# A change to a kernel

A Trainium2 kernel in raw Bass. Each change is traced through the code before it is run; then its result is given, and at the end why.

## The inputs

The reference program's inputs, by name, type and shape:

~~~text
L0_attn_x: float32 [4, 512, 128]
L0_attn_emb_weight: float32 [32, 16]
L0_attn_qkv_w: float32 [3072, 128]
L0_attn_o_w: float32 [128, 1024]
L0_ffn_router_w: float32 [160, 128]
L0_ffn_expert_bias: float32 [160]
L0_ffn_w_gate: float32 [160, 64, 128]
L0_ffn_w_down: float32 [160, 128, 64]
L0_ffn_w_gate_shared: float32 [64, 128]
L0_ffn_w_down_shared: float32 [128, 64]
L0_c: float32 [4, 128]
L0_wmod: float32 [128, 768]
~~~

## The kernel

This version passes the check below. Parts that the changes do not touch are left out, as marked.

~~~python
import math
from contextlib import ExitStack
import numpy as np
import concourse.bass as bass
from concourse import mybir
from concourse.alu_op_type import AluOpType as ALU
F32 = mybir.dt.float32
F32R = mybir.dt.float32r
ACT = mybir.ActivationFunctionType
AX = mybir.AxisListType
P = 128
B, S, D = 4, 512, 128
H, HD = 16, 64
NBUCKET, MAXDIST = 32, 128
E, I, TOPK = 160, 64, 8
ROUTED = 2.5
LN_EPS, SUM_EPS = 1e-5, 1e-9
T = B * S
QT = S // P
NT = T // P
HPAIRS = H // 2
UNITS = 2 * QT
EPAIRS = E // 2
STRIP = 2 * S - P
QKV = 3 * H * HD
HIGH, LOW = 0, 1
PASSES = ((HIGH, HIGH), (HIGH, LOW), (LOW, HIGH))
BANK_PROJ, BANK_S, BANK_T, BANK_O, BANK_Y = 0, 2, 4, 6, 7
BANK_ACC, BANK_G = 0, 4
DEPTH = 4
HALF = T // 2
ROUND = 2 * DEPTH
LAG = 3
def adaln_block(nc, x, emb, qkv_t, o_t, router_t, expert_bias, gate_t_in, down_t, gate_shared_t,
                down_shared_t, c_t, wmod, bucket_onehot, identity, out):
    G = HPAIRS * UNITS
    PAIR_STACKED = 4 * 16
    STACKED = PAIR_STACKED * HPAIRS // 2
    bias_rows = nc.dram_tensor("bias_rows", [H, 2 * S], F32, kind="Internal").ap()
    comb_rows = nc.dram_tensor("comb_rows", [EPAIRS, 2, T], F32, kind="Internal").ap()
    ctx = ExitStack()
    with ctx:
        def sb(name, shape, dt=F32):
            return ctx.enter_context(nc.sbuf_tensor(name, shape, dt))
        def sem(name):
            return ctx.enter_context(nc.semaphore(name))
        ps = ctx.enter_context(nc.psum_tensor("ps", [P, 8, 512], F32))
# ... lines 48 to 50 left out
        woT = sb("woT", [P, HPAIRS, D])
# ... lines 52 to 54 left out
        PT = sb("PT", [P, 2, 2 * QT * S])
# ... lines 56 to 61 left out
        kLow = (k_low[:, :, :], hT[:, 0, :, :])
        v_sb = sb("v_sb", [P, 2, QT, 4 * HD])
        prob = sb("prob", [P, UNITS, S])
        oT = sb("oT", [P, 2, S])
        yT = sb("yT", [P, S])
        nmax = sb("nmax", [P, UNITS])
        rsum = sb("rsum", [P, UNITS])
        rinv = sb("rinv", [P, UNITS])
        modT = sb("modT", [P, 6, B])
        gate_t = sb("gate_t", [P, 2, B])
        cT = sb("cT", [P, B])
# ... lines 73 to 80 left out
        ebias = sb("ebias", [P, 2])
        values = v_sb[:, :, :, :].rearrange("p a t n -> p (a t n)")
        onehot = work[0:NBUCKET, 0:2 * S]
        row_sb = work[0:H, 2 * S:4 * S]
        xn = work[:, 2048:4096].rearrange("p (n d) -> p n d", d=D)
        qkv_in = work[:, 4096:4096 + QKV]
        h_full = (prob[:, 0, :], work[:, 4096 + QKV:4096 + QKV + S], work[:, 4096 + QKV + S:8192],
                  prob[:, UNITS - 1, :])
        wmod_sb = strips[:, 0:6 * D]
        emb_sb = strips[0:NBUCKET, 6 * D:6 * D + H]
# ... lines 91 to 93 left out
        top8 = work[:, 6656:6784].rearrange("p (n k) -> p n k", k=TOPK)
        tsum = sb("tsum", [P, 2, NT])
        comb = strips[:, 0:NT * E].rearrange("p (n e) -> p n e", e=E)
        probsT = strips[:, NT * E:NT * E + T]
        probsT2 = strips[0:E - P, NT * E + T:NT * E + 2 * T]
        cb = strips[:, 0:DEPTH * T].rearrange("p (r t) -> p r t", r=DEPTH)
        combT = strips[:, 8192:8192 + T]
        combT2 = strips[0:E - P, 10240:10240 + T]
        w_in = strips[:, 12288:12288 + DEPTH * 2 * P].rearrange("p (r n) -> p r n", r=DEPTH)
        wT_flat = wT[:, :, :].rearrange("p a n -> p (a n)")
        w_parts = wT_flat[:, 0:DEPTH * 4 * P].rearrange("p (r m n) -> p r m n", r=DEPTH, m=2)
        silu = values.rearrange("p (a n) -> p a n", a=2)
        weighted = work[:, 0:4 * HALF].rearrange("p (a n) -> p a n", n=HALF)
        h_high = stack[:, :, :, :, :].rearrange("p a b c s -> p (a b c s)").rearrange("p (a n) -> p a n", n=HALF)
        h_low = wT_flat[:, 2 * HALF:6 * HALF].rearrange("p (a n) -> p a n", n=HALF)
        hw = prob[:, 0:B, :]
        ld = {n: sem("ld_" + n) for n in ("ident", "c", "wmod", "emb", "onehot", "x0", "x", "qkv0", "qkv1", "ow",
                                          "small", "row", "hcur") + tuple(
            f"strips{n}" for n in range(HPAIRS))}
        sil_done, mod_mm = sem("sil_done"), sem("mod_mm")
        row_mm, row_out = sem("row_mm"), sem("row_out")
        grp_mm, grp_high, grp_used = sem("grp_mm"), sem("grp_high"), sem("grp_used")
        var_done, std_done, xn_done, full_done = sem("var_done"), sem("std_done"), sem("xn_done"), sem("full_done")
        dve_step, s_stats = sem("dve_step"), sem("new_stats")
        w_high, w_split = sem("w_high"), sem("w_split")
        s_qk, s_qkh, s_qkl = sem("qk_projected"), sem("qk_high"), sem("qk_low")
        s_stack = [[sem("stack_even0"), sem("stack_even1")], [sem("stack_odd0"), sem("stack_odd1")]]
        s_s, s_ttr, s_exp, s_t = sem("scores"), sem("biased"), sem("exped"), sem("transposed")
        s_ca, s_cd = sem("copied_by_act"), sem("copied_by_dve")
        s_v, s_vc, s_pv = sem("v_projected"), sem("v_copied"), sem("pv_done")
        s_rinv, s_prob, s_o = sem("sums_inverted"), sem("normalised"), sem("o_copied")
        s_ymm, s_yg, s_ytr, s_x2 = sem("y_added"), sem("y_gated"), sem("y_transposed"), sem("x_updated")
        s_comb_late, s_first_rows = sem("combine_late"), sem("first_rows_loaded")
        s_back, s_kept = sem("probs_transposed"), sem("top_kept")
        s_lg, s_sig, s_comb, s_ctr, s_cev, s_cst = (sem("logits"), sem("sigmoid"), sem("combine"),
                                                    sem("comb_transposed"), sem("comb_copied"), sem("comb_stored"))
        s_sg, s_ss, s_sd = sem("shared_gate"), sem("shared_silu"), sem("shared_down")
        s_wi = [sem(f"weights_loaded{r}") for r in range(DEPTH)]
        s_cb = [sem(f"rows_loaded{r}") for r in range(DEPTH)]
        s_wh, s_w = sem("weights_high"), sem("weights_split")
        s_g, s_silu, s_mul, s_d = sem("gated"), sem("silu_done"), sem("weighted"), sem("down_done")
        s_hh, s_hl = sem("weighted_high"), sem("weighted_low")
        s_z, s_ztr, s_fin, s_out = sem("z_done"), sem("z_transposed"), sem("final"), sem("stored")
        QKV_STEPS = (0, 2, 4, 1, 3, 5)
        FIRST_ORDER = (0, 3, 1, 2)
        FIRST_BANKS = (BANK_S, BANK_O, BANK_Y, BANK_T + 1)
        X2_AHEAD = 1
        def copied(b, g):
            return (s_ca if g % 2 == 0 else s_cd), b * (G // 2) + (g // 2 + 1)
        def copy_unit(copy, n, u):
            head, qt = divmod(u, QT)
            dst = PT[:, n % 2, head * QT * S:(head + 1) * QT * S].rearrange("p (k s) -> p k s", s=S)
            return copy(dst[:, :, qt * P:(qt + 1) * P],
                        ps[:, BANK_T + u % 2, :].rearrange("p (k s) -> p k s", s=P))
        LOGITS = (BANK_PROJ, BANK_S, BANK_PROJ, BANK_S)
        PROBS = (BANK_O, BANK_T, BANK_O, BANK_T)
        COMBS = (BANK_S, BANK_S, BANK_O, BANK_T)
        apart = sem("apart")
        block = ctx.enter_context(nc.Block())
        @block.sync
        def _(sp):
            def load_x(batches, name):
                sp.dma_start(x_all[:, batches, :].rearrange("p b (t d) -> p b t d", d=D),
                             x[batches].rearrange("b (t p) d -> p b t d", p=P)).then_inc(ld[name], 16)
            def load_qkv(part):
                sp.dma_start(qkv_in.rearrange("p (n c) -> p n c", n=3)[:, :, part * 512:(part + 1) * 512],
                             qkv_t.rearrange("p (n c) -> p n c", n=3)[:, :, part * 512:(part + 1) * 512]
                             ).then_inc(ld[f"qkv{part}"], 16)
            load_x(slice(0, 1), "x0")
            sp.dma_start(emb_sb, emb).then_inc(ld["emb"], 16)
            sp.dma_start(onehot, bucket_onehot).then_inc(ld["onehot"], 16)
# ... lines 165 to 167 left out
            load_qkv(0)
            load_x(slice(1, B), "x")
            sp.wait_ge(row_out, 2)
            sp.dma_start(bias_rows, row_sb).then_inc(ld["row"], 16)
            sp.wait_ge(ld["row"], 16)
            sp.wait_ge(mod_mm, 1)
            def load_strips(n):
                src = bass.AP(bias_rows.tensor, 2 * n * 2 * S, [[1, P], [2 * S, 2], [1, STRIP]])
                sp.dma_start(strip3[:, 2 * n:2 * n + 2, :], src).then_inc(ld[f"strips{n}"], 16)
            load_strips(0)
            load_qkv(1)
            def stack_pair(b, n):
                par = n % 2
                if n >= 2:
                    sp.wait_ge(s_s, b * G + UNITS * (n - 1))
                    sp.sem_inc(apart, 1)
                projected = b * HPAIRS + (n + 1)
                halves = ((0, slice(0, HD), slice(HD, P)), (1, slice(HD, P), slice(0, HD)))
                sp.wait_ge(s_qkh, projected)
                sp.sem_inc(apart, 1)
                for head, own, _ in halves:
                    sp.dma_start(stack[own, par, head, :, :].bitcast(F32),
                                 qkH[own, :, :].bitcast(F32)).then_inc(s_stack[par][head], 16)
                sp.wait_ge(s_qkl, projected)
                sp.sem_inc(apart, 1)
                for head, own, other in halves:
                    sp.dma_start(stack[other, par, head, :, :].bitcast(F32),
                                 qk[own, 0:4:3, :].bitcast(F32)).then_inc(s_stack[par][head], 16)
                    sp.dma_start(kLow[par][own, head, :].bitcast(F32),
                                 qkL[own, 1, :].bitcast(F32)).then_inc(s_stack[par][head], 16)
                    sp.dma_start(kLow[par][other, head, :].bitcast(F32),
                                 qkL[own, 1, :].bitcast(F32)).then_inc(s_stack[par][head], 16)
            stack_pair(0, 0)
            load_strips(1)
            stack_pair(0, 1)
            load_strips(2)
            sp.dma_start(woT[:, :, :], o_t.rearrange("(n p) d -> p n d", p=P)).then_inc(ld["ow"], 16)
            stack_pair(0, 2)
            load_strips(3)
# ... lines 207 to 225 left out
            def load_weights(i, r):
                at = i * (DEPTH * P) + r * P
                sp.dma_start(w_in[:, r, 0:P], gate_t_in[:, bass.ds(at, P)]).then_inc(s_wi[r], 16)
                sp.dma_start(w_in[:, r, P:2 * P], down_t[bass.ds(at, P), :]).then_inc(s_wi[r], 16)
            def load_rows(i, r, tokens=slice(0, T), loaded=None):
                for half in range(2):
                    row = comb_rows[bass.ds(i * DEPTH + r, 1), half, tokens]
                    sp.dma_start(cb[half * I:(half + 1) * I, r, tokens], row.broadcast_to(
                        [I, tokens.stop - tokens.start])).then_inc(loaded or s_cb[r], 16)
# ... lines 235 to 261 left out
            sp.wait_ge(s_out, 16 * B)
        @block.tensor
        def _(pe):
            pe.wait_ge(ld["emb"], 16)
            pe.wait_ge(ld["onehot"], 16)
            for half in range(2):
                nc.tensor.matmul(ps[0:H, BANK_PROJ + half, :], emb_sb, onehot[:, half * 512:(half + 1) * 512],
                                 start=True, stop=True).then_inc(row_mm, 1)
            pe.wait_ge(sil_done, 1)
            pe.wait_ge(ld["wmod"], 16)
            for j in range(6):
                last = nc.tensor.matmul(ps[:, BANK_O, j * B:(j + 1) * B], wmod_sb[:, j * D:(j + 1) * D], cS[:, :],
                                        start=True, stop=True)
            last.then_inc(mod_mm, 1)
            pe.wait_ge(ld["ident"], 16)
            def transpose_first(b):
                pe.wait_ge(xn_done, b + 1)
                for t in range(QT):
                    last = nc.tensor.transpose(ps[:, FIRST_BANKS[b], t * P:(t + 1) * P], xn[:, QT * b + t, :],
                                               ident[:, :])
                last.then_inc(grp_mm, 1)
            def project_qk(b, n):
# ... lines 284 to 288 left out
                if n >= 2:
                    pe.wait_ge(s_vc, b * HPAIRS + n)
                for part in range(2):
                    for k, (a, m) in enumerate(PASSES):
                        last = nc.tensor.matmul(ps[:, BANK_PROJ + part, :],
                                                wT[:, a, part * H * HD + hp * P:part * H * HD + (hp + 1) * P],
                                                hcur[:, m, :], start=k == 0, stop=k == 2)
                last.then_inc(s_qk, 1)
            def project_v(b, i):
                half, hp = i % 2, 2 * (i // 2) % HPAIRS
                pe.wait_ge(s_qkl, b * HPAIRS + max(i + 1, 2))
                for t in (2 * half, 2 * half + 1):
                    for k, (a, m) in enumerate(PASSES):
                        last = nc.tensor.matmul(
                            ps[:, BANK_PROJ + half, (t % 2) * 256:(t % 2 + 1) * 256],
                            hcur[:, a, t * P:(t + 1) * P],
                            wT[:, m, 2 * H * HD + hp * P:2 * H * HD + (hp + 2) * P],
                            start=k == 0, stop=k == 2)
                last.then_inc(s_v, 1)
            def scores(b, n, u):
                head, qt = divmod(u, QT)
                par, g = n % 2, n * UNITS + u
                if qt == 0:
                    pe.wait_ge(s_stack[par][head], b * STACKED + PAIR_STACKED * (n // 2 + 1))
                if g >= 2:
                    pe.wait_ge(s_ttr, b * G + (g - 1))
                nc.tensor.matmul(ps[:, BANK_S + g % 2, :], stack[:, par, head, 0, qt * P:(qt + 1) * P],
                                 stack[:, par, head, 1, :], start=True, stop=False)
                nc.tensor.matmul(ps[:, BANK_S + g % 2, :], stack[:, par, head, 0, qt * P:(qt + 1) * P],
                                 kLow[par][:, head, :], start=False, stop=True).then_inc(s_s, 1)
            def transpose_probs(b, n, u):
                g = UNITS * n + u
                pe.wait_ge(s_prob, b * G + (g + 1))
                if g >= 2:
                    pe.wait_ge(*copied(b, g - 2))
                for kb in range(QT):
                    last = nc.tensor.transpose(ps[:, BANK_T + u % 2, kb * P:(kb + 1) * P],
                                               prob[:, u, kb * P:(kb + 1) * P], ident[:, :])
                last.then_inc(s_t, 1)
            def attend(b, n, kb):
                if kb == 0:
                    for unit in (UNITS - 2, UNITS - 1):
                        pe.wait_ge(*copied(b, UNITS * n + unit))
                    pe.wait_ge(s_vc, b * HPAIRS + (2 * (n // 2) + 2))
                    if n >= 1:
                        pe.wait_ge(s_o, b * HPAIRS + n)
                for head in range(2):
                    last = nc.tensor.matmul(
                        ps[head * HD:(head + 1) * HD, BANK_O, :],
                        v_sb[:, (n // 2) % 2, kb, (n % 2) * P + head * HD:(n % 2) * P + (head + 1) * HD],
                        PT[:, n % 2, (head * QT + kb) * S:(head * QT + kb + 1) * S],
                        start=kb == 0, stop=kb == QT - 1, skip_group_check=True)
                if kb == QT - 1:
                    last.then_inc(s_pv, 1)
            def project_out(b, n):
                hp = n % HPAIRS
                pe.wait_ge(s_o, b * HPAIRS + (n + 1))
                if hp == 0:
                    pe.wait_ge(s_x2, b + (n // HPAIRS + X2_AHEAD))
                nc.tensor.matmul(ps[:, BANK_Y, :], woT[:, hp, :], oT[:, n % 2, :], start=hp == 0,
                                 stop=hp == HPAIRS - 1, skip_group_check=True).then_inc(s_ymm, 1)
            def transpose_y(b):
                pe.wait_ge(s_yg, b + 1)
                for t in range(QT):
                    last = nc.tensor.transpose(ps[:, BANK_Y, t * P:(t + 1) * P], yT[:, t * P:(t + 1) * P], ident[:, :])
                last.then_inc(s_ytr, 1)
            def pair(b, n, final=False):
                scores(b, n, 0)
                scores(b, n, 1)
                if n >= 2:
                    attend(b, n - 2, 2)
                    attend(b, n - 2, 3)
                if n == 0:
                    project_qk(b, 1)
                if n >= 1:
                    transpose_probs(b, n - 1, 4)
                    transpose_probs(b, n - 1, 5)
                scores(b, n, 2)
                scores(b, n, 3)
                if n == 0:
                    pe.wait_ge(w_split, 3)
                    project_v(b, 0)
                if not (final and n >= HPAIRS - 1):
                    project_v(b, n + 1)
                if n >= 2:
                    project_out(b, n - 2)
                if n >= 1:
                    transpose_probs(b, n - 1, 6)
                    transpose_probs(b, n - 1, 7)
                scores(b, n, 4)
                scores(b, n, 5)
                if n >= 1:
                    attend(b, n - 1, 0)
                    attend(b, n - 1, 1)
                transpose_probs(b, n, 0)
                transpose_probs(b, n, 1)
                scores(b, n, 6)
                scores(b, n, 7)
                if n == HPAIRS + 1:
                    transpose_y(b)
                if not (final and n >= HPAIRS - 2):
                    project_qk(b, n + 2)
                transpose_probs(b, n, 2)
                transpose_probs(b, n, 3)
            transpose_first(0)
            pe.wait_ge(row_out, 2)
            pe.wait_ge(w_split, 2)
            pe.wait_ge(grp_used, 1)
            project_qk(0, 0)
            for b in range(1, B):
                transpose_first(b)
            pair(0, 0)
            pair(0, 1)
            pe.wait_ge(w_split, 6)
            pe.wait_ge(ld["ow"], 16)
            for b in range(B - 1):
                for n in range(2, HPAIRS + 2):
                    pair(b, n)
            for n in range(2, HPAIRS):
                pair(B - 1, n, True)
            attend(B - 1, HPAIRS - 2, 2)
            attend(B - 1, HPAIRS - 2, 3)
            transpose_probs(B - 1, HPAIRS - 1, 4)
            transpose_probs(B - 1, HPAIRS - 1, 5)
            project_out(B - 1, HPAIRS - 2)
            transpose_probs(B - 1, HPAIRS - 1, 6)
            transpose_probs(B - 1, HPAIRS - 1, 7)
            for kb in range(QT):
                attend(B - 1, HPAIRS - 1, kb)
            project_out(B - 1, HPAIRS - 1)
            transpose_y(B - 1)
            def transpose_normed(b):
                pe.wait_ge(xn_done, B + b + 1)
                for t in range(QT):
                    last = nc.tensor.transpose(ps[:, BANK_S + b, t * P:(t + 1) * P], xn2[:, QT * b + t, :], ident[:, :])
                last.then_inc(grp_mm, 1)
            def logits(b):
                pe.wait_ge(full_done, B + max(b, 1) + 1)
                if b >= 2:
                    pe.wait_ge(s_sig, 2 * (b - 1))
                nc.tensor.matmul(ps[:, LOGITS[b], :], routerT[:, 0:P], h2[:, b, :], start=True,
                                 stop=True).then_inc(s_lg, 1)
                nc.tensor.matmul(ps[0:E - P, LOGITS[b] + 1, :], routerT[:, P:E], h2[:, b, :], start=True,
                                 stop=True).then_inc(s_lg, 1)
            def transpose_sigmoids(b):
                pe.wait_ge(s_sig, 2 * (b + 1))
                if b >= 2:
                    pe.wait_ge(s_kept, b - 1)
                if b == 1:
                    pe.wait_ge(full_done, 2 * B)
                for t in range(QT):
                    at = ps[:, PROBS[b] + t // 2, (t % 2) * E:(t % 2 + 1) * E]
                    n = b * S + t * P
                    nc.tensor.transpose(at[:, 0:P], probsT[:, n:n + P], ident[:, :])
                    last = nc.tensor.transpose(at[:, P:E], probsT2[:, n:n + P], ident[0:E - P, 0:E - P])
                last.then_inc(s_back, 1)
            def transpose_comb(b):
                if b < 2:
                    pe.wait_ge(s_comb, b + 1)
                else:
                    pe.wait_ge(s_comb_late, b - 1)
                if b == 0:
                    pe.wait_ge(s_ss, B)
                if b == 1:
                    pe.wait_ge(s_cev, 2)
                bank = COMBS[b]
                for t in range(QT):
                    nc.tensor.transpose(ps[:, bank, t * P:(t + 1) * P], comb[:, QT * b + t, 0:P], ident[:, :])
                for t in range(QT):
                    last = nc.tensor.transpose(ps[0:E - P, bank + 1, t * P:(t + 1) * P], comb[:, QT * b + t, P:E],
                                               ident[:, :])
                last.then_inc(s_ctr, 1)
# ... lines 461 to 473 left out
            def shared_gate(b):
                pe.wait_ge(s_sig, 2 * (2 + (b >= 2) + 1))
                nc.tensor.matmul(ps[0:I, BANK_ACC + b, :], wgsT[:, :], h2[:, b, :], start=True,
                                 stop=True).then_inc(s_sg, 1)
            shared_gate(0)
            shared_gate(1)
# ... lines 480 to 482 left out
            def shared_down(b):
                pe.wait_ge(s_ss, b + 1)
                return nc.tensor.matmul(ps[:, BANK_ACC + b, :], wdsT[:, :], hw[0:I, b, :], start=True, stop=False,
                                        skip_group_check=True)
# ... lines 487 to 494 left out
            shared_down(3).then_inc(s_sd, 1)
            def product(bank, weights, rows, start, stop):
                for k, (a, m) in enumerate(PASSES):
                    for c in range(2):
                        last = nc.tensor.matmul(ps[:, bank + c, :], weights(a), rows(m, c), start=start and k == 0,
                                                stop=stop and k == 2, skip_group_check=True)
                return last
            def gate(i, k):
                r, half = divmod(k, 2)
                return product(BANK_G + 2 * half, lambda a: w_parts[:, r, a, 0:P],
                               lambda m, c: hT[:, 2 * half + c, m, :], True, True)
            def down(k, stop):
                k = k % ROUND
                r, half = divmod(k, 2)
                ring = (h_high, h_low)
                return product(BANK_ACC + 2 * half, lambda a: w_parts[:, r, a, P:2 * P],
                               lambda m, c: ring[m][:, k % 4, c * S:(c + 1) * S], False, stop)
            def round_of(i, first):
                for k in range(ROUND):
                    r, half = divmod(k, 2)
                    if half == 0:
                        pe.wait_ge(s_w, i * DEPTH + (r + 1))
                    if not (first and k < 2):
                        pe.wait_ge(s_silu, i * ROUND + (k - 1))
                    gate(i, k).then_inc(s_g, 1)
                    if not (first and k < LAG):
                        pe.wait_ge(s_hl, i * ROUND + (k + 1 - LAG))
                        down(k - LAG, False).then_inc(s_d, 1)
            rounds = EPAIRS // DEPTH
            pe.wait_ge(s_cev, 2 * B)
# ... lines 525 to 540 left out
        def _(act):
            act.wait_ge(ld["c"], 16)
            nc.scalar.activation(cS[:, :], cT[:, :], ACT.Silu).then_inc(sil_done, 1)
            def deviation(tiles, count):
                act.wait_ge(var_done, count)
                nc.scalar.activation(std[:, tiles], mv[:, tiles, 1], ACT.Sqrt).then_inc(std_done, 1)
            def qkv_high(part):
                act.wait_ge(ld[f"qkv{part}"], 16)
                for k in QKV_STEPS[3 * part:3 * part + 3]:
                    nc.scalar.mul(wT[:, HIGH, k * 512:(k + 1) * 512], qkv_in[:, k * 512:(k + 1) * 512],
                                  HD ** -0.5 if k < 2 else 1.0).then_inc(w_high, 1)
            def first_high(n):
                b = FIRST_ORDER[n]
                act.wait_ge(full_done, n + 1)
                nc.scalar.copy(hcur[:, HIGH, :] if b == 0 else hT[:, b, HIGH, :], h_full[b]).then_inc(grp_high, 1)
            deviation(slice(0, QT), 1)
            for half in range(2):
                act.wait_ge(row_mm, half + 1)
                nc.scalar.copy(row_sb[:, half * 512:(half + 1) * 512], ps[0:H, BANK_PROJ + half, :]).then_inc(row_out, 1)
            qkv_high(0)
            first_high(0)
            def qk_high(b, n):
                act.wait_ge(s_qk, b * HPAIRS + (n + 1))
                if n >= 1:
                    for head in range(2):
                        act.wait_ge(s_stack[(n - 1) % 2][head], b * STACKED + PAIR_STACKED * ((n - 1) // 2 + 1))
                nc.scalar.copy(qkH[:, :, :], ps[:, BANK_PROJ:BANK_PROJ + 2, :]).then_inc(s_qkh, 1)
            def exponential(b, n, u):
                act.wait_ge(s_ttr, b * G + (UNITS * n + u + 1))
                nc.scalar.activation(prob[:, u, :], prob[:, u, :], ACT.Exp, bias=nmax[:, u:u + 1],
                                     scale=-1.0, accum_out=rsum[:, u:u + 1]).then_inc(s_exp, 1)
            def copy_probs(b, n, u):
                act.wait_ge(s_t, b * G + (UNITS * n + u + 1))
                if u == 0 and n >= 2:
                    act.wait_ge(s_pv, b * HPAIRS + (n - 1))
                copy_unit(nc.scalar.copy, n, u).then_inc(s_ca, 1)
            def copy_v(b, i):
                act.wait_ge(s_v, b * HPAIRS + (i + 1))
                half = i % 2
                nc.scalar.copy(v_sb[:, (i // 2) % 2, 2 * half:2 * half + 2, :].rearrange("p t n -> p (t n)"),
                               ps[:, BANK_PROJ + half, :]).then_inc(s_vc, 1)
            def pair(b, n, final=False):
                exponential(b, n, 0)
                exponential(b, n, 1)
                if n == 0:
                    qk_high(b, 1)
                if n >= 1:
                    copy_probs(b, n - 1, 4)
                exponential(b, n, 2)
                exponential(b, n, 3)
                if n == 0:
                    copy_v(b, 0)
                if not (final and n >= HPAIRS - 1):
                    copy_v(b, n + 1)
                if n >= 1:
                    copy_probs(b, n - 1, 6)
                exponential(b, n, 4)
                exponential(b, n, 5)
                if n == 0:
                    first_high(2)
                    first_high(3)
                copy_probs(b, n, 0)
                exponential(b, n, 6)
                exponential(b, n, 7)
                if not (final and n >= HPAIRS - 2):
                    qk_high(b, n + 2)
                copy_probs(b, n, 2)
# ... lines 608 to 623 left out
            def modulate(b):
                act.wait_ge(grp_mm, B + b + 1)
                nc.scalar.activation(h2[:, b, :], ps[:, BANK_S + b, :], ACT.Identity, bias=modT[:, 3, b:b + 1],
                                     scale=modT[:, 4, b:b + 1]).then_inc(full_done, 1)
            def sigmoids(b):
                for part, (rows, to) in enumerate(((slice(0, P), probsT), (slice(0, E - P), probsT2))):
                    act.wait_ge(s_lg, 2 * b + part + 1)
                    nc.scalar.activation(to[:, b * S:(b + 1) * S], ps[rows, LOGITS[b] + part, :], ACT.Sigmoid,
                                         bias=ebias[rows, part:part + 1]).then_inc(s_sig, 1)
# ... lines 633 to 641 left out
            def scale_comb(b):
                act.wait_ge(s_kept, b + 1)
                for t in range(QT * b, QT * (b + 1)):
                    last = nc.scalar.activation(comb[:, t, :], comb[:, t, :], ACT.Copy, scale=tsum[:, 1, t:t + 1])
                last.then_inc(s_comb, 1)
            def copy_comb(b):
                act.wait_ge(s_ctr, b + 1)
                bank = COMBS[b]
                nc.scalar.copy(combT[:, b * S:(b + 1) * S], ps[:, bank, :]).then_inc(s_cev, 1)
                nc.scalar.copy(combT2[:, b * S:(b + 1) * S], ps[0:E - P, bank + 1, :]).then_inc(s_cev, 1)
            for b in range(B):
                act.wait_ge(s_sg, b + 1)
# ... lines 654 to 658 left out
            def weights_high(i, r):
                act.wait_ge(s_wi[r], i * 32 + 32)
                nc.scalar.copy(w_parts[:, r, HIGH, :], w_in[:, r, :]).then_inc(s_wh, 1)
            def product_high(i, k):
                act.wait_ge(s_mul, i * ROUND + (k + 1))
                nc.scalar.copy(h_high[:, k % 4, :], weighted[:, k % 4, :]).then_inc(s_hh, 1)
            def round_of(i, first, final):
                for k in range(ROUND):
                    r, half = divmod(k, 2)
                    act.wait_ge(s_g, i * ROUND + (k + 1))
                    if not (first and k < 2):
                        act.wait_ge(s_mul, i * ROUND + (k - 1))
                    nc.scalar.activation(silu[:, k % 2, :], ps[:, BANK_G + 2 * half:BANK_G + 2 * half + 2, :].rearrange(
                        "p c s -> p (c s)"), ACT.Silu).then_inc(s_silu, 1)
                    if not (first and k == 0):
                        product_high(i, k - 1)
                    if half == 1 and not (final and r >= DEPTH - 2):
                        weights_high(i + (r + 2) // DEPTH, (r + 2) % DEPTH)
            rounds = EPAIRS // DEPTH
            weights_high(0, 0)
            weights_high(0, 1)
            round_of(0, True, False)
            with act.Fori(1, rounds - 1) as i:
                round_of(i, False, False)
            round_of(rounds - 1, False, True)
            product_high(rounds, -1)
            for b in range(B):
                act.wait_ge(s_d, rounds * ROUND - (b < 2))
                nc.scalar.activation(hw[:, b, :], ps[:, BANK_ACC + b, :], ACT.Copy,
                                     scale=modT[:, 5, b:b + 1]).then_inc(s_z, 1)
        @block.gpsimd
        def _(pool):
            def normalise(b, n, u):
                if u % 2 == 0:
                    pool.wait_ge(s_rinv, b * (G // 2) + (UNITS * n + u) // 2 + 1)
                nc.gpsimd.tensor_scalar(prob[:, u, :], prob[:, u, :], rinv[:, u:u + 1], None,
                                        ALU.mult).then_inc(s_prob, 1)
            for b in range(B):
                for n in range(HPAIRS):
                    for u in range(UNITS):
                        normalise(b, n, u)
        @block.vector
        def _(dve):
            steps = [0]
            def then(ins):
                steps[0] += 1
                ins.then_inc(dve_step, 1)
                dve.wait_ge(dve_step, steps[0])
            def statistics(b):
                for t in range(QT):
                    last = nc.vector.bn_stats(stats[:, QT * b + t, :], x_all[:, b, t * D:(t + 1) * D])
                then(last)
                for t in range(QT):
                    last = nc.vector.bn_aggr(mv[:, QT * b + t, :], stats[:, QT * b + t, :])
                return last
            def add_eps(tiles):
                nc.vector.tensor_scalar_add(mv[:, tiles, 1], mv[:, tiles, 1], LN_EPS).then_inc(var_done, 1)
            def invert_deviation(tiles, count):
                dve.wait_ge(std_done, count)
                then(nc.vector.reciprocal(rstd[:, tiles], std[:, tiles]))
            def norm(b, dst):
                for n in range(QT * b, QT * (b + 1)):
                    last = nc.vector.tensor_scalar(dst[:, n, :], x_all[:, b, (n % QT) * D:(n % QT + 1) * D],
                                                   mv[:, n, 0:1], rstd[:, n:n + 1], ALU.subtract, ALU.mult)
                last.then_inc(xn_done, 1)
            def qkv_low(n):
                k = QKV_STEPS[n]
                dve.wait_ge(w_high, n + 1)
                nc.vector.scalar_tensor_tensor(
                    out=wT[:, LOW, k * 512:(k + 1) * 512], in0=qkv_in[:, k * 512:(k + 1) * 512],
                    scalar=HD ** -0.5 if k < 2 else 1.0, in1=wT[:, HIGH, k * 512:(k + 1) * 512].bitcast(F32),
                    op0=ALU.mult, op1=ALU.subtract).then_inc(w_split, 1)
            def modulate(n):
                b = FIRST_ORDER[n]
                dve.wait_ge(grp_mm, b + 1)
                nc.vector.tensor_scalar(h_full[b], ps[:, FIRST_BANKS[b], :], modT[:, 1, b:b + 1], modT[:, 0, b:b + 1],
                                        ALU.mult, ALU.add).then_inc(full_done, 1)
            def modulated_low(n, dst, src):
                dve.wait_ge(grp_high, n + 1)
                nc.vector.tensor_tensor(dst[:, LOW, :], src, dst[:, HIGH, :].bitcast(F32),
                                        ALU.subtract).then_inc(grp_used, 1)
            def first_low(n):
                b = FIRST_ORDER[n]
                modulated_low(n, hcur if b == 0 else hT[:, b, :, :], h_full[b])
            def sign_gates():
                for j in (2, 5):
                    then(nc.vector.tensor_scalar(gate_t[:, 0, :], modT[:, j, :], 0.0, 2.0, ALU.is_ge, ALU.mult))
                    then(nc.vector.scalar_tensor_tensor(out=gate_t[:, 1, :], in0=modT[:, j, :], scalar=-1.0,
                                                        in1=modT[:, j, :], op0=ALU.mult, op1=ALU.max))
                    then(nc.vector.tensor_scalar(gate_t[:, 1, :], gate_t[:, 1, :], 0.25, None, ALU.max))
                    then(nc.vector.scalar_tensor_tensor(out=modT[:, j, :], in0=gate_t[:, 0, :], scalar=-1.0,
                                                        in1=gate_t[:, 1, :], op0=ALU.add, op1=ALU.mult))
            dve.wait_ge(ld["x0"], 16)
            then(statistics(0))
            add_eps(slice(0, QT))
            invert_deviation(slice(0, QT), 1)
            norm(0, xn)
            dve.wait_ge(mod_mm, 1)
            then(nc.vector.tensor_copy(modT[:, :, :].rearrange("p j b -> p (j b)"), ps[:, BANK_O, 0:6 * B]))
            for j in (1, 4):
                then(nc.vector.tensor_scalar_add(modT[:, j, :], modT[:, j, :], 1.0))
            modulate(0)
            qkv_low(0)
# ... lines 762 to 768 left out
            def qk_low(b, n):
                dve.wait_ge(s_qkh, b * HPAIRS + (n + 1))
                nc.vector.tensor_tensor(qkL[:, :, :], ps[:, BANK_PROJ:BANK_PROJ + 2, :],
                                        qkH[:, :, :].bitcast(F32), ALU.subtract).then_inc(s_qkl, 1)
            def add_bias(b, n, u):
# ... lines 774 to 778 left out
                if n >= 1:
                    dve.wait_ge(s_t, b * G + (g - UNITS + 1))
                dve.sem_inc(apart, 1)
                if u == 0 and b == 0 and n < HPAIRS:
# ... lines 783 to 789 left out
            def copy_probs(b, n, u):
                dve.wait_ge(s_t, b * G + (UNITS * n + u + 1))
                if u == 1 and n >= 2:
                    dve.wait_ge(s_pv, b * HPAIRS + (n - 1))
                copy_unit(nc.vector.tensor_copy, n, u).then_inc(s_cd, 1)
            def invert_sums(b, n, u):
                g = UNITS * n + u
                dve.wait_ge(s_exp, b * G + (g + 2))
                if n >= 1:
                    dve.wait_ge(s_prob, b * G + (g - UNITS + 2))
                nc.vector.reciprocal(rinv[:, u:u + 2], rsum[:, u:u + 2]).then_inc(s_rinv, 1)
            def copy_o(b, n):
                dve.wait_ge(s_pv, b * HPAIRS + (n + 1))
                if n >= 2:
                    dve.wait_ge(s_ymm, b * HPAIRS + (n - 1))
                nc.vector.tensor_copy(oT[:, n % 2, :], ps[:, BANK_O, :]).then_inc(s_o, 1)
            def gate_y(b):
                dve.wait_ge(s_ymm, b * HPAIRS + HPAIRS)
                nc.vector.tensor_scalar(yT[:, :], ps[:, BANK_Y, :], modT[:, 2, bass.ds(b, 1)], None,
                                        ALU.mult).then_inc(s_yg, 1)
            def new_statistics(b):
                dve.wait_ge(s_x2, b + (1 + X2_AHEAD))
                for t in range(QT):
                    last = nc.vector.bn_stats(
                        stats[:, bass.ds(b * QT + t, 1), :].rearrange("p o k -> p (o k)"),
                        x_all[:, bass.ds(b, 1), t * D:(t + 1) * D].rearrange("p o d -> p (o d)"))
                last.then_inc(s_stats, 1)
            def update_x(b):
                dve.wait_ge(s_ytr, b + 1)
                x_b = x_all[:, bass.ds(b, 1), :].rearrange("p o n -> p (o n)")
                nc.vector.tensor_tensor(x_b, x_b, ps[:, BANK_Y, :], ALU.add).then_inc(s_x2, 1)
            def pair(b, n, final=False):
                add_bias(b, n, 0)
                add_bias(b, n, 1)
                if n == 0:
                    first_low(1)
                    qk_low(b, 1)
                if n == 2 and b >= 1:
                    update_x(b - 1)
                    new_statistics(b - 1)
                if n >= 2:
                    copy_o(b, n - 2)
                if n >= 1:
                    copy_probs(b, n - 1, 5)
                invert_sums(b, n, 0)
                add_bias(b, n, 2)
                add_bias(b, n, 3)
                if n == 0:
                    modulate(2)
                    modulate(3)
                if n >= 1:
                    copy_probs(b, n - 1, 7)
                invert_sums(b, n, 2)
                add_bias(b, n, 4)
                add_bias(b, n, 5)
                if n == HPAIRS + 1:
                    gate_y(b)
                if n == 0:
                    qkv_low(3)
                    qkv_low(4)
                    qkv_low(5)
                copy_probs(b, n, 1)
                invert_sums(b, n, 4)
                add_bias(b, n, 6)
                add_bias(b, n, 7)
                if n == 0:
                    first_low(2)
                    first_low(3)
                copy_probs(b, n, 3)
                invert_sums(b, n, 6)
                if not (final and n >= HPAIRS - 2):
                    qk_low(b, n + 2)
            qk_low(0, 0)
            then(statistics(3))
            add_eps(slice(QT, NT))
            invert_deviation(slice(QT, NT), 2)
            for b in range(1, B):
                norm(b, xn)
            modulate(1)
            pair(0, 0)
            pair(0, 1)
            sign_gates()
            for b in range(B - 1):
                for n in range(2, HPAIRS + 2):
                    pair(b, n)
            for n in range(2, HPAIRS):
                pair(B - 1, n, True)
            copy_o(B - 1, HPAIRS - 2)
            copy_probs(B - 1, HPAIRS - 1, 5)
            copy_probs(B - 1, HPAIRS - 1, 7)
            copy_o(B - 1, HPAIRS - 1)
            gate_y(B - 1)
            update_x(B - 1)
            new_statistics(B - 1)
            dve.wait_ge(s_stats, B)
            for n in range(NT):
                last = nc.vector.bn_aggr(mv[:, n, :], stats[:, n, :])
            then(last)
            add_eps(slice(0, NT))
            invert_deviation(slice(0, NT), 3)
            for b in range(B):
                norm(b, xn2)
            def keep_top(b):
                first = QT * b
                tiles = slice(first, first + QT)
                banks = PROBS[b]
                probs = [ps[:, banks + t // 2, (t % 2) * E:(t % 2 + 1) * E] for t in range(QT)]
                dve.wait_ge(s_back, b + 1)
                for t in range(QT):
                    last = nc.vector.max(top8[:, first + t, :], probs[t])
                then(last)
                sums, scales = tsum[:, 0, tiles], tsum[:, 1, tiles]
                def replace(t):
                    return nc.vector.match_replace(comb[:, first + t, :], top8[:, first + t, :], probs[t], 0.0)
                nc.vector.tensor_reduce(sums, top8[:, tiles, :], AX.X, ALU.add).then_inc(dve_step, 1)
                replace(0)
                dve.wait_ge(dve_step, steps[0] + 1)
                nc.vector.tensor_scalar_add(sums, sums, SUM_EPS).then_inc(dve_step, 1)
                replace(1)
                dve.wait_ge(dve_step, steps[0] + 2)
                nc.vector.reciprocal(scales, sums).then_inc(dve_step, 1)
                replace(2)
                dve.wait_ge(dve_step, steps[0] + 3)
                nc.vector.tensor_scalar(scales, scales, ROUTED, None, ALU.mult).then_inc(dve_step, 1)
                steps[0] += 4
                then(replace(3))
# ... lines 916 to 921 left out
            for b in range(2, B):
                dve.wait_ge(s_kept, b + 1)
                for t in range(QT * b, QT * (b + 1)):
                    last = nc.vector.tensor_scalar(comb[:, t, :], comb[:, t, :], tsum[:, 1, t:t + 1], None, ALU.mult)
                last.then_inc(s_comb_late, 1)
            for b in range(B):
                modulated_low(B + b, hT[:, b, :, :], h2[:, b, :])
            def weights_low(i, r):
                dve.wait_ge(s_wh, i * DEPTH + (r + 1))
                nc.vector.tensor_tensor(w_parts[:, r, LOW, :], w_in[:, r, :], w_parts[:, r, HIGH, :].bitcast(F32),
                                        ALU.subtract).then_inc(s_w, 1)
            def product_low(i, k):
                dve.wait_ge(s_hh, i * ROUND + (k + 1))
                nc.vector.tensor_tensor(h_low[:, k % 4, :], weighted[:, k % 4, :], h_high[:, k % 4, :].bitcast(F32),
                                        ALU.subtract).then_inc(s_hl, 1)
            def round_of(i, first, final):
                for k in range(ROUND):
                    r, half = divmod(k, 2)
                    if first and k == 0:
                        dve.wait_ge(s_first_rows, 32)
                    elif half == 0 or (first and k == 1):
                        dve.wait_ge(s_cb[r], i * 32 + 32)
                    dve.wait_ge(s_silu, i * ROUND + (k + 1))
                    if not (first and k < 4):
                        dve.wait_ge(s_hl, i * ROUND + (k - 3))
                    nc.vector.tensor_tensor(weighted[:, k % 4, :], silu[:, k % 2, :],
                                            cb[:, r, half * HALF:(half + 1) * HALF], ALU.mult).then_inc(s_mul, 1)
                    if not (first and k == 0):
                        product_low(i, k - 1)
# ... lines 951 to 966 left out
    half = NBUCKET // 2
# ... lines 968 to 979 left out
_LAYOUT = {
# ... lines 981 to 993 left out
def kernel(**inputs):
# ... lines 995 to 1001 left out
    for name, a in given:
        arrays[f"in_{name}"] = a
        args.append(nc.dram_tensor(f"in_{name}", a.shape, mybir.dt.from_np(a.dtype), kind="ExternalInput").ap())
    out = nc.dram_tensor("out_block", (B, S, D), F32, kind="ExternalOutput").ap()
# ... lines 1006 to 1009 left out
~~~

## The check

Each version is built for the chip and then run in the instruction-level simulator with its race detector on. The run must end, and the outputs must be finite and agree with the reference within bounds. A version can fail by a data race, a semaphore race, a deadlock, NaN or inf, wrong values, a read of memory that it has not written, or a refusal by the build. The simulator fills memory that was never written with NaN and refuses most reads of bytes that still belong to an earlier tile. The race detector takes semaphore waits and drains, with what follows from them, as order. Queue order serves between TensorE's matmuls and transposes, except in the row-tile case below; on another engine it does not order a compute instruction's write after an earlier compute instruction's read, whatever the distance. It also counts as data races, when nothing orders them, two engines on one PSUM bank and 32-partition quadrant, reads included; two matmuls from different row tiles of one tiling mode into one bank and quadrant; and two Pool instructions in which different Q7 cores both read or both write the same 16 partitions, the cores being counted from each operand's start partition. A wait on an engine's compute instruction covers its earlier compute instructions. Most reads of SBUF or PSUM bytes last written under another tensor's name are refused, padding included.

## Change 1, to the kernel above

~~~diff
--- before.py
+++ after.py
@@ -121,6 +121,7 @@
         s_s, s_ttr, s_exp, s_t = sem("scores"), sem("biased"), sem("exped"), sem("transposed")
         s_ca, s_cd = sem("copied_by_act"), sem("copied_by_dve")
         s_v, s_vc, s_pv = sem("v_projected"), sem("v_copied"), sem("pv_done")
+        s_prob_last = sem("last_normalised")
         s_rinv, s_prob, s_o = sem("sums_inverted"), sem("normalised"), sem("o_copied")
         s_ymm, s_yg, s_ytr, s_x2 = sem("y_added"), sem("y_gated"), sem("y_transposed"), sem("x_updated")
         s_comb_late, s_first_rows = sem("combine_late"), sem("first_rows_loaded")
@@ -318,7 +319,10 @@
                                  kLow[par][:, head, :], start=False, stop=True).then_inc(s_s, 1)
             def transpose_probs(b, n, u):
                 g = UNITS * n + u
-                pe.wait_ge(s_prob, b * G + (g + 1))
+                if b == B - 1 and g == G - 1:
+                    pe.wait_ge(s_prob_last, 1)
+                else:
+                    pe.wait_ge(s_prob, b * G + (g + 1))
                 if g >= 2:
                     pe.wait_ge(*copied(b, g - 2))
                 for kb in range(QT):
@@ -340,6 +344,29 @@
                         start=kb == 0, stop=kb == QT - 1, skip_group_check=True)
                 if kb == QT - 1:
                     last.then_inc(s_pv, 1)
+            def attend_last(half):
+                queries = slice(2 * half * P, 2 * (half + 1) * P)
+                n = HPAIRS - 1
+                for unit in (QT + 2 * half, QT + 2 * half + 1):
+                    pe.wait_ge(*copied(B - 1, UNITS * n + unit))
+                if half == 0:
+                    pe.wait_ge(s_vc, B * HPAIRS)
+                    pe.wait_ge(s_o, (B - 1) * HPAIRS + n)
+                for kb in range(QT):
+                    for head in range(2):
+                        at = (head * QT + kb) * S
+                        last = nc.tensor.matmul(
+                            ps[head * HD:(head + 1) * HD, BANK_O, queries],
+                            v_sb[:, (n // 2) % 2, kb, (n % 2) * P + head * HD:(n % 2) * P + (head + 1) * HD],
+                            PT[:, n % 2, at + queries.start:at + queries.stop],
+                            start=kb == 0, stop=kb == QT - 1, skip_group_check=True)
+                last.then_inc(s_pv, 1)
+            def project_last(half):
+                queries = slice(2 * half * P, 2 * (half + 1) * P)
+                n = HPAIRS - 1
+                pe.wait_ge(s_o, (B - 1) * HPAIRS + (n + 1 + half))
+                nc.tensor.matmul(ps[:, BANK_Y, queries], woT[:, n, :], oT[:, n % 2, queries], start=False,
+                                 stop=True, skip_group_check=True).then_inc(s_ymm, 1)
             def project_out(b, n):
                 hp = n % HPAIRS
                 pe.wait_ge(s_o, b * HPAIRS + (n + 1))
@@ -412,10 +439,11 @@
             transpose_probs(B - 1, HPAIRS - 1, 5)
             project_out(B - 1, HPAIRS - 2)
             transpose_probs(B - 1, HPAIRS - 1, 6)
+            attend_last(0)
             transpose_probs(B - 1, HPAIRS - 1, 7)
-            for kb in range(QT):
-                attend(B - 1, HPAIRS - 1, kb)
-            project_out(B - 1, HPAIRS - 1)
+            attend_last(1)
+            project_last(0)
+            project_last(1)
             transpose_y(B - 1)
             def transpose_normed(b):
                 pe.wait_ge(xn_done, B + b + 1)
@@ -695,7 +723,7 @@
                                         ALU.mult).then_inc(s_prob, 1)
             for b in range(B):
                 for n in range(HPAIRS):
-                    for u in range(UNITS):
+                    for u in range(UNITS - (b == B - 1 and n == HPAIRS - 1)):
                         normalise(b, n, u)
         @block.vector
         def _(dve):
@@ -874,11 +902,24 @@
                     pair(b, n)
             for n in range(2, HPAIRS):
                 pair(B - 1, n, True)
+            dve.wait_ge(s_rinv, B * G // 2)
+            nc.vector.tensor_scalar(prob[:, UNITS - 1, :], prob[:, UNITS - 1, :], rinv[:, UNITS - 1:UNITS], None,
+                                    ALU.mult).then_inc(s_prob_last, 1)
             copy_o(B - 1, HPAIRS - 2)
             copy_probs(B - 1, HPAIRS - 1, 5)
             copy_probs(B - 1, HPAIRS - 1, 7)
-            copy_o(B - 1, HPAIRS - 1)
-            gate_y(B - 1)
+            for half in range(2):
+                dve.wait_ge(s_pv, (B - 1) * HPAIRS + (HPAIRS + half))
+                if half == 0:
+                    dve.wait_ge(s_ymm, (B - 1) * HPAIRS + (HPAIRS - 2))
+                nc.vector.tensor_copy(oT[:, (HPAIRS - 1) % 2, 2 * half * P:2 * (half + 1) * P],
+                                      ps[:, BANK_O, 2 * half * P:2 * (half + 1) * P]).then_inc(s_o, 1)
+            for half in range(2):
+                dve.wait_ge(s_ymm, (B - 1) * HPAIRS + (HPAIRS + half))
+                last = nc.vector.tensor_scalar(yT[:, 2 * half * P:2 * (half + 1) * P],
+                                               ps[:, BANK_Y, 2 * half * P:2 * (half + 1) * P],
+                                               modT[:, 2, B - 1:B], None, ALU.mult)
+            last.then_inc(s_yg, 1)
             update_x(B - 1)
             new_statistics(B - 1)
             dve.wait_ge(s_stats, B)
~~~

### Trace

1. The diff, hunk by hunk.
- New semaphore `s_prob_last`.
- `transpose_probs`: for b = 3, g = 63, PE waits on `s_prob_last` instead of `s_prob`.
- New `attend_last(half)`: matmuls into `BANK_O` (bank 6), columns 0:256 or 256:512. It waits on `s_ca`, `s_cd`, `s_vc` and `s_o`, and increments `s_pv`.
- New `project_last(half)`: one matmul into `BANK_Y` (bank 7), half the columns, `start=False`. It waits on `s_o` and increments `s_ymm`.
- PE tail order: transpose 6, `attend_last(0)`, transpose 7, `attend_last(1)`, `project_last(0)`, `project_last(1)`, `transpose_y`.
- Pool skips `normalise(3, 7, 7)`.
- DVE normalises `prob[:, 7, :]` itself. `copy_o(3, 7)` and `gate_y(3)` are each split into two halves.

2. Constants: QT = 4, HPAIRS = 8, UNITS = 8, G = 64, (B-1)·HPAIRS = 24. Does the condition `b == B - 1 and g == G - 1` catch other calls? Batches 0 to 2 run n up to 9, but b = 3 occurs only with `range(2, HPAIRS)` and in the tail. There g = 8n+u = 63 only for n = 7, u = 7, so one call is affected.

3. Pool now makes 255 increments of `s_prob`. Is 256 still awaited? The largest PE wait is unit 6: 192 + 63 = 255. `invert_sums(3, 7, 6)` waits for 192 + (62 - 8 + 2) = 248. No printed wait needs 256.

4. The new DVE normalise. `s_rinv` gets 4 increments per pair over 32 pairs, 128 in all, and the wait is `B * G // 2` = 128. That increment sits on `invert_sums(3, 7, 6)`, which writes `rinv[:, 6:8]` after `s_exp >= 192 + 64 = 256`. So the read of `rinv[:, 7:8]` and the in-place access to `prob[:, 7, :]` both follow their writers. Both operands are fp32 SBUF starting at partition 0, legal for DVE. Pool may still be working on unit 6, which uses `prob[:, 6, :]` and `rinv[:, 6:7]`. Those bytes are disjoint.

5. `attend_last(0)` reads PT columns for qt 0 and 1 of both heads, written by units 0, 1, 4 and 5. It waits `copied(3, 60)` = `s_ca >= 96 + 31 = 127` and `copied(3, 61)` = `s_cd >= 127`. ACT copies even units and DVE odd ones, and a wait covers the engine's earlier instructions, so units 0 and 1 are included. `attend_last(1)` waits `s_ca >= 128` and `s_cd >= 128` for units 6 and 7, which also cover units 2 and 3. `s_vc >= 32` equals the old 24 + (6 + 2). `s_o >= 31` equals the old 24 + 7 and is met by `copy_o(3, 6)`, the previous reader of bank 6.

6. Can the tail deadlock? DVE order: normalise, `copy_o(3, 6)` (`s_o` = 31), copy 5, copy 7, the two O halves, the two Y halves.
- `attend_last(0)` needs copy 5, which needs `s_t >= 192 + 62 = 254` from transpose 5, earlier on PE. It raises `s_pv` to 32.
- Transpose 7 needs `s_prob_last` and copy 5, and raises `s_t` to 256.
- Copy 7 follows, then `attend_last(1)` raises `s_pv` to 33.
- The O halves raise `s_o` to 32 and 33, and the projections raise `s_ymm` to 32 and 33.

Every wait is met by an instruction that does not depend on the waiter. ACT's tail copies are in left-out lines.

7. Accumulation in bank 6. The Trainium skill, page PSUM — Partial Sum Buffer, states that a `first_mm` matmul clears the written-bits, not the data, over the whole bank on the quadrants it writes. Head 0 writes partitions 0:64 and head 1 writes 64:128, so the two groups use different quadrants. `attend_last(1)` clears half 0's bits only after half 0's group has ended, since matmuls complete in program order. Half 0's data survives for the copy.

8. Accumulation in bank 7. `project_out(3, 0)` started the group over all 512 columns, and pairs 1 to 6 added to it. The bits are set, so both `start=False` halves add. The values are as before.

9. Does the DVE read of bank 6, half 0, meet the PE write of half 1? The read is `tensor_copy(oT[..., 0:256], ps[:, BANK_O, 0:256])` after `s_pv >= 24 + 8 = 32`. The writes are the eight matmuls of `attend_last(1)` into `ps[..., BANK_O, 256:512]`, together covering all four quadrants.
- Those matmuls are released by `s_cd >= 128`, the increment of `copy_probs(3, 7, 7)`. That instruction stands directly before the half-0 copy on DVE, so the wait does not cover the copy.
- The `s_o` wait in `attend_last` is under `if half == 0`, and its value 31 does not cover this copy either.
- Transpose 7 waits only on `s_prob_last` and `s_cd >= 127`.
- On the DVE side, the waits before the copy are `s_pv >= 32`, `s_ymm >= 30` and `s_t >= 256`. All are met by PE instructions ahead of `attend_last(1)`.

Neither access is ordered before the other. The same PSUM page states that two engines on one bank and quadrant collide even at disjoint columns, and the check counts this as a data race. Both accesses become ready when copy 7 finishes, so they also overlap in time.

10. The write side of that copy: `oT[:, 1, :]` was last read by `project_out(3, 5)`, increment 24 + 6 = 30 of `s_ymm`. The wait is 24 + (8 - 2) = 30, which closes it for both halves.

11. The half-1 copy waits `s_pv >= 33`, after all writes to bank 6. `project_last(0)` waits `s_o >= 32` and `project_last(1)` waits `s_o >= 33`, each matching the half of `oT` it reads.

12. Bank 7 in the gate loop. The half-0 read of `ps[:, BANK_Y, 0:256]` waits `s_ymm >= 32`, met by `project_last(0)`. `project_last(1)` writes columns 256:512 of the same bank after `s_o >= 33`, which comes from the DVE instruction just before that read. No wait links the read and the write, so this is a second conflict of the same kind, later in the stream.

13. Removed waits. `attend` waited for units 6 and 7, `s_vc` and `s_o`, and step 5 finds each again. `project_out` with hp = 7 had only the `s_o` wait. `s_yg` sits on the last half and covers the first, so `transpose_y(3)` still sees 4. `s_pv`, `s_o` and `s_ymm` each end at 33, and the waits for 32 and 33 each map to one increment of one engine. `add_bias` and `project_qk` are partly left out and are not relied on. One added semaphore and no new memory give no reason for a refusal.

14. The counts, the accumulation bits and the liveness hold. Two PSUM bank conflicts remain, both unordered on every schedule. The first met is DVE's half-0 read of bank 6 against the matmuls of `attend_last(1)`. The bank 7 conflict follows it. The forecast is a data race reported on `BANK_O` in the last pair of the last batch.

Verdict before the run: it fails with a data race (chance of passing: 4 in 100).

### Result

The version failed with a data race.

~~~text
PsumBankConflict: PSUM bank conflict (core 0): PE WRITE(ps) and the earlier DVE READ(ps) both use PSUM bank 6, partitions 0-31, and nothing orders them: the earlier instruction is DVE instruction #929 and engine PE is only synchronized with DVE instructions through #928.
Prior Instruction I-8105 : DVE TensorCopy wait:S[y_added]>=30 out=[dt.float32@oT_set+512:[[1024, 128], [1, 256]]] in=[dt.float32@ps_set+3072:[[4096, 128], [1, 256]]]  update:S[o_copied]++1
Current Instruction I-4028 :  PE Matmult wait:S[copied_by_dve]>=128 out=[dt.float32@ps_set+3328:[[4096, 64], [1, 256]]] in=[dt.float32@PT_set+4352:[[8192, 128], [1, 256]], dt.float32@v_sb_set+1152:[[2048, 128], [1, 64]]] start_tensor_calc=True stop_tensor_calc=False tile_size=(128, 64) tile_position=(0, 0) 
~~~

## Trying a fix

Step 9 found it: DVE #929 is the `S[y_added]>=30` copy of bank 6, half 0; PE's `S[copied_by_dve]>=128` reaches only #928. `attend_last(1)` needs `s_o >= 32`. Step 12's bank 7 conflict needs the first gate half to await both projections, `s_ymm >= 33`.

~~~diff
--- before.py
+++ after.py
@@ -352,5 +352,5 @@
                 if half == 0:
                     pe.wait_ge(s_vc, B * HPAIRS)
-                    pe.wait_ge(s_o, (B - 1) * HPAIRS + n)
+                pe.wait_ge(s_o, (B - 1) * HPAIRS + n + half)
                 for kb in range(QT):
                     for head in range(2):
@@ -916,5 +916,5 @@
                                       ps[:, BANK_O, 2 * half * P:2 * (half + 1) * P]).then_inc(s_o, 1)
             for half in range(2):
-                dve.wait_ge(s_ymm, (B - 1) * HPAIRS + (HPAIRS + half))
+                dve.wait_ge(s_ymm, (B - 1) * HPAIRS + (HPAIRS + 1))
                 last = nc.vector.tensor_scalar(yT[:, 2 * half * P:2 * (half + 1) * P],
                                                ps[:, BANK_Y, 2 * half * P:2 * (half + 1) * P],
~~~

`attend_last(0)` still waits for 31 and `attend_last(1)` now for 32, raised by a copy that needs only `s_pv >= 32`, so no cycle forms. Both gate halves follow `project_last(1)`, whose own wait of 33 precedes them on DVE. No count or buffer changes. The remaining risk is a left-out wait for 256 on `s_prob`, or one on `s_pv`, `s_o` or `s_ymm` at 32 that now comes one half early. Chance of passing: 88 in 100.

The patched version passed the check.

The pass confirms that the patched version orders both pairs; it was not run on a chip. The bank 7 line was not tested alone. The patch cures both faults, but gives up overlapping half 0's copy with `attend_last(1)` and its gate with `project_last(1)`. A semaphore from that gate to `project_last(1)` is another remedy. "needs only `s_pv >= 32`" is false: that copy also waits `s_ymm >= 30`.

## Why change 1 failed

The rule is in the message and in the Trainium skill, page PSUM — Partial Sum Buffer: two engines on one bank and 32-partition quadrant must be ordered, even at disjoint columns. In the original kernel, `copy_o` and `gate_y` each waited for the finished bank.

By that page a chip is harmed when the two accesses overlap: `PSUM_COLLISION`, status 1004, wrong data for the reader (not run).

The trace in hindsight. Step 9 decided it, and the message bears it out; it also confirms step 10's `s_ymm >= 30`. Step 9's overlap in time is not run: the message reports missing order, and those matmuls also wait on `s_ca >= 128`. Step 6 rested on ACT's tail copies in left-out lines; the patched version's pass settles that they arrive. Step 12's bank 7 conflict follows from the code, but no run reported it: the first run stopped at bank 6, and the patched version already orders that pair.

To carry over. When a matmul group and its evacuation are split into column halves for overlap, check that the read of one half and the PE write of the next use different PSUM banks or quadrants, or are linked by a wait. Disjoint columns of one bank and quadrant do not separate them.
